# Hand-over from the first graph-attention layer (phase C) to the second (phase D): prologue work for graph groups 0 to 3 hoisted ahead of the last C steps on all engines

A Trainium2 kernel in raw Bass, reviewed for correctness before it was run.

## The reference

~~~python
import numpy as np
import jax
import jax.numpy as jnp
def _softmax(x, axis=-1):
    return jax.nn.softmax(x, axis=axis)
def _gelu(x):
    return jax.nn.gelu(x, approximate=True)
def _silu(x):
    return jax.nn.silu(x)
def _sigmoid(x):
    return jax.nn.sigmoid(x)
def _layernorm(x, axis=-1, eps=1e-05):
    m = jnp.mean(x, axis=axis, keepdims=True)
    v = jnp.var(x, axis=axis, keepdims=True)
    return (x - m) / jnp.sqrt(v + eps)
def _scatter_add(tgt, idx, src, axis=0):
    return tgt.at[idx].add(src)
def _segment_sum(src, seg, n):
    return jax.ops.segment_sum(src, seg, n)
kernel_name = 'mk_adj_seq_d2_adj_r2_edc3fb'
def setup_inputs(seed: int=0):
    np.random.seed(seed)
    _w = jnp.asarray
    def _rec_inputs():
        import jax
        import jax.numpy as jnp
        _gk = jax.random.key(seed)
        x = -0.0002928 + 1 * jax.random.normal(jax.random.fold_in(_gk, 1), (64, 128, 256), jnp.float32)
        _a = jax.random.bernoulli(jax.random.fold_in(_gk, 2), 0.015625, (64, 128, 128))
        _a = jnp.logical_or(_a, jnp.swapaxes(_a, -1, -2))
        _a = jnp.logical_or(_a, jnp.eye(128, dtype=bool))
        _af = _a.astype(jnp.float32)
        adj = _af
        return (x, adj)
    x, adj = _rec_inputs()
    def _L0_gnn_setup():
        import jax, jax.numpy as jnp
        import numpy as np
        import math
        D_MODEL = 256
        NHEAD = 8
        HEAD_DIM = D_MODEL // NHEAD
        LN_EPS = 1e-05
        def _layernorm(x, g, b):
            mu = jnp.mean(x, axis=-1, keepdims=True)
            var = jnp.mean(jnp.square(x - mu), axis=-1, keepdims=True)
            return (x - mu) * jax.lax.rsqrt(var + LN_EPS) * g + b
        key = jax.random.key(seed)
        ks = jax.random.split(key, 12)
        B, N, D = (4, 1024, D_MODEL)
        s = 1.0 / math.sqrt(D)
        inp = {'hidden': jax.random.normal(ks[0], (B, N, D), jnp.float32), 'adjacency': (jax.random.uniform(ks[1], (B, N, N)) > 0.98).astype(jnp.float32), 'Wq': jax.random.normal(ks[2], (D, D), jnp.float32) * s, 'bq': jnp.zeros((D,), jnp.float32), 'Wk': jax.random.normal(ks[3], (D, D), jnp.float32) * s, 'bk': jnp.zeros((D,), jnp.float32), 'Wv': jax.random.normal(ks[4], (D, D), jnp.float32) * s, 'bv': jnp.zeros((D,), jnp.float32), 'Wo': jax.random.normal(ks[5], (D, D), jnp.float32) * s, 'bo': jnp.zeros((D,), jnp.float32), 'g1': jnp.ones((D,), jnp.float32), 'b1': jnp.zeros((D,), jnp.float32), 'g2': jnp.ones((D,), jnp.float32), 'b2': jnp.zeros((D,), jnp.float32), 'Wf1': jax.random.normal(ks[6], (D, 4 * D), jnp.float32) * s, 'bf1': jnp.zeros((4 * D,), jnp.float32), 'Wf2': jax.random.normal(ks[7], (4 * D, D), jnp.float32) * (1.0 / math.sqrt(4 * D)), 'bf2': jnp.zeros((D,), jnp.float32)}
        return inp
    _L0_gnn_all = _L0_gnn_setup()
    _L0_gnn_in = {k: v for k, v in _L0_gnn_all.items() if k in ('Wq', 'bq', 'Wk', 'bk', 'Wv', 'bv', 'Wo', 'bo', 'g1', 'b1', 'g2', 'b2', 'Wf1', 'bf1', 'Wf2', 'bf2')}
    del _L0_gnn_all
    def _L1_gnn_setup():
        import jax, jax.numpy as jnp
        import numpy as np
        EPS = 1e-06
        ALPHA = 0.2
        def layer_norm(x, g, b):
            mu = jnp.mean(x, axis=-1, keepdims=True)
            var = jnp.mean(jnp.square(x - mu), axis=-1, keepdims=True)
            return (x - mu) * jax.lax.rsqrt(var + EPS) * g + b
        def graph_attention(x, bias, W, a_src, a_dst):
            B, N, D = x.shape
            H, Dh = a_src.shape
            h = jnp.einsum('bnd,dhk->bhnk', x, W.reshape(D, H, Dh))
            s = jnp.einsum('bhnk,hk->bhn', h, a_src)
            t = jnp.einsum('bhnk,hk->bhn', h, a_dst)
            e = jax.nn.leaky_relu(s[:, :, :, None] + t[:, :, None, :], ALPHA)
            e = e + bias[:, None, :, :]
            attn = jax.nn.softmax(e, axis=-1)
            out = jnp.einsum('bhij,bhjk->bhik', attn, h)
            return out.transpose(0, 2, 1, 3).reshape(B, N, H * Dh)
        key = jax.random.key(seed)
        ks = jax.random.split(key, 8)
        B, N, D, H = (2, 1024, 256, 8)
        Dh = D // H
        sc = 1.0 / np.sqrt(D)
        return {'x': jax.random.normal(ks[0], (B, N, D), jnp.float32), 'bias': jax.random.normal(ks[1], (B, N, N), jnp.float32), 'W1': jax.random.normal(ks[2], (D, D), jnp.float32) * sc, 'a_src1': jax.random.normal(ks[3], (H, Dh), jnp.float32) * sc, 'a_dst1': jax.random.normal(ks[4], (H, Dh), jnp.float32) * sc, 'g1': jnp.ones((D,), jnp.float32), 'b1': jnp.zeros((D,), jnp.float32), 'W2': jax.random.normal(ks[5], (D, D), jnp.float32) * sc, 'a_src2': jax.random.normal(ks[6], (1, D), jnp.float32) * sc, 'a_dst2': jax.random.normal(ks[7], (1, D), jnp.float32) * sc, 'g2': jnp.ones((D,), jnp.float32), 'b2': jnp.zeros((D,), jnp.float32)}
    _L1_gnn_all = _L1_gnn_setup()
    _L1_gnn_in = {k: v for k, v in _L1_gnn_all.items() if k in ('W1', 'a_src1', 'a_dst1', 'g1', 'b1', 'W2', 'a_src2', 'a_dst2', 'g2', 'b2')}
    del _L1_gnn_all
    return {'x': x, 'adj': adj, 'L0_gnn_Wq': _L0_gnn_in['Wq'], 'L0_gnn_bq': _L0_gnn_in['bq'], 'L0_gnn_Wk': _L0_gnn_in['Wk'], 'L0_gnn_bk': _L0_gnn_in['bk'], 'L0_gnn_Wv': _L0_gnn_in['Wv'], 'L0_gnn_bv': _L0_gnn_in['bv'], 'L0_gnn_Wo': _L0_gnn_in['Wo'], 'L0_gnn_bo': _L0_gnn_in['bo'], 'L0_gnn_g1': _L0_gnn_in['g1'], 'L0_gnn_b1': _L0_gnn_in['b1'], 'L0_gnn_g2': _L0_gnn_in['g2'], 'L0_gnn_b2': _L0_gnn_in['b2'], 'L0_gnn_Wf1': _L0_gnn_in['Wf1'], 'L0_gnn_bf1': _L0_gnn_in['bf1'], 'L0_gnn_Wf2': _L0_gnn_in['Wf2'], 'L0_gnn_bf2': _L0_gnn_in['bf2'], 'L1_gnn_W1': _L1_gnn_in['W1'], 'L1_gnn_a_src1': _L1_gnn_in['a_src1'], 'L1_gnn_a_dst1': _L1_gnn_in['a_dst1'], 'L1_gnn_g1': _L1_gnn_in['g1'], 'L1_gnn_b1': _L1_gnn_in['b1'], 'L1_gnn_W2': _L1_gnn_in['W2'], 'L1_gnn_a_src2': _L1_gnn_in['a_src2'], 'L1_gnn_a_dst2': _L1_gnn_in['a_dst2'], 'L1_gnn_g2': _L1_gnn_in['g2'], 'L1_gnn_b2': _L1_gnn_in['b2']}
def reference(x, adj, L0_gnn_Wq, L0_gnn_bq, L0_gnn_Wk, L0_gnn_bk, L0_gnn_Wv, L0_gnn_bv, L0_gnn_Wo, L0_gnn_bo, L0_gnn_g1, L0_gnn_b1, L0_gnn_g2, L0_gnn_b2, L0_gnn_Wf1, L0_gnn_bf1, L0_gnn_Wf2, L0_gnn_bf2, L1_gnn_W1, L1_gnn_a_src1, L1_gnn_a_dst1, L1_gnn_g1, L1_gnn_b1, L1_gnn_W2, L1_gnn_a_src2, L1_gnn_a_dst2, L1_gnn_g2, L1_gnn_b2):
    import jax
    import jax.numpy as jnp
    def _L0_gnn_ref(hidden, adjacency, Wq, bq, Wk, bk, Wv, bv, Wo, bo, g1, b1, g2, b2, Wf1, bf1, Wf2, bf2):
        import jax, jax.numpy as jnp
        import numpy as np
        import math
        D_MODEL = 256
        NHEAD = 8
        HEAD_DIM = D_MODEL // NHEAD
        LN_EPS = 1e-05
        def _layernorm(x, g, b):
            mu = jnp.mean(x, axis=-1, keepdims=True)
            var = jnp.mean(jnp.square(x - mu), axis=-1, keepdims=True)
            return (x - mu) * jax.lax.rsqrt(var + LN_EPS) * g + b
        B, N, D = hidden.shape
        H, Hd = (NHEAD, HEAD_DIM)
        normed = _layernorm(hidden, g1, b1)
        q = (normed @ Wq + bq).reshape(B, N, H, Hd).transpose(0, 2, 1, 3)
        k = (normed @ Wk + bk).reshape(B, N, H, Hd).transpose(0, 2, 1, 3)
        v = (normed @ Wv + bv).reshape(B, N, H, Hd).transpose(0, 2, 1, 3)
        logits = jnp.einsum('bhnd,bhmd->bhnm', q, k) / math.sqrt(Hd)
        adj = adjacency[:, None, :, :]
        logits = logits + (2.0 * adj - 1.0)
        weights = jax.nn.softmax(logits, axis=-1)
        weights = weights * (0.25 + 0.75 * adj)
        weights = weights / jnp.maximum(weights.sum(axis=-1, keepdims=True), 1e-06)
        attended = jnp.einsum('bhnm,bhmd->bhnd', weights, v)
        attended = attended.transpose(0, 2, 1, 3).reshape(B, N, D)
        hidden = hidden + attended @ Wo + bo
        h2 = _layernorm(hidden, g2, b2)
        ff = jax.nn.gelu(h2 @ Wf1 + bf1, approximate=False) @ Wf2 + bf2
        return hidden + ff
    def _L1_gnn_ref(x, bias, W1, a_src1, a_dst1, g1, b1, W2, a_src2, a_dst2, g2, b2):
        import jax, jax.numpy as jnp
        import numpy as np
        EPS = 1e-06
        ALPHA = 0.2
        def layer_norm(x, g, b):
            mu = jnp.mean(x, axis=-1, keepdims=True)
            var = jnp.mean(jnp.square(x - mu), axis=-1, keepdims=True)
            return (x - mu) * jax.lax.rsqrt(var + EPS) * g + b
        def graph_attention(x, bias, W, a_src, a_dst):
            B, N, D = x.shape
            H, Dh = a_src.shape
            h = jnp.einsum('bnd,dhk->bhnk', x, W.reshape(D, H, Dh))
            s = jnp.einsum('bhnk,hk->bhn', h, a_src)
            t = jnp.einsum('bhnk,hk->bhn', h, a_dst)
            e = jax.nn.leaky_relu(s[:, :, :, None] + t[:, :, None, :], ALPHA)
            e = e + bias[:, None, :, :]
            attn = jax.nn.softmax(e, axis=-1)
            out = jnp.einsum('bhij,bhjk->bhik', attn, h)
            return out.transpose(0, 2, 1, 3).reshape(B, N, H * Dh)
        attn_in = layer_norm(x, g1, b1)
        attn = graph_attention(attn_in, bias, W1, a_src1, a_dst1) + x
        attn_in2 = layer_norm(attn, g2, b2)
        out = graph_attention(attn_in2, bias, W2, a_src2, a_dst2) + attn
        return out
    x = _L0_gnn_ref(x, adj, L0_gnn_Wq, L0_gnn_bq, L0_gnn_Wk, L0_gnn_bk, L0_gnn_Wv, L0_gnn_bv, L0_gnn_Wo, L0_gnn_bo, L0_gnn_g1, L0_gnn_b1, L0_gnn_g2, L0_gnn_b2, L0_gnn_Wf1, L0_gnn_bf1, L0_gnn_Wf2, L0_gnn_bf2)
    x = _L1_gnn_ref(x, adj, L1_gnn_W1, L1_gnn_a_src1, L1_gnn_a_dst1, L1_gnn_g1, L1_gnn_b1, L1_gnn_W2, L1_gnn_a_src2, L1_gnn_a_dst2, L1_gnn_g2, L1_gnn_b2)
    return x
_drawn_inputs = setup_inputs
def setup_inputs(seed=0):
    import zlib
    import numpy as np
    out = dict(_drawn_inputs(seed))
    spreads = {'L0_gnn_bq': (0.0, 0.304),
     'L0_gnn_bk': (0.0, 0.8),
     'L0_gnn_bv': (0.0, 0.1),
     'L0_gnn_bo': (0.0, 0.1),
     'L0_gnn_g1': (1.0, 0.2),
     'L0_gnn_b1': (0.0, 0.1),
     'L0_gnn_g2': (1.0, 0.2),
     'L0_gnn_b2': (0.0, 0.1),
     'L0_gnn_bf1': (0.0, 0.1),
     'L0_gnn_bf2': (0.0, 0.1),
     'L1_gnn_g1': (1.0, 0.2),
     'L1_gnn_b1': (0.0, 0.1),
     'L1_gnn_g2': (1.0, 0.2),
     'L1_gnn_b2': (0.0, 0.1)}
    factors = {'L1_gnn_a_src1': 5.222, 'L1_gnn_a_src2': 3.045}
    for name, (base, spread) in spreads.items():
        noise = np.random.default_rng([zlib.crc32(name.encode()), seed]).standard_normal(out[name].shape)
        drawn = base * np.exp(spread * noise) if base else spread * noise
        out[name] = jnp.asarray(drawn.astype(out[name].dtype))
    for name, factor in factors.items():
        out[name] = (out[name] * factor).astype(out[name].dtype)
    return out
~~~

## The kernel before

This version passed the check below.

Parts that the change does not touch are left out, as marked.

~~~python
from contextlib import ExitStack
import concourse.bass as bass
from concourse import mybir
F32 = mybir.dt.float32
F32R = mybir.dt.float32r
ALU = mybir.AluOpType
ACT = mybir.ActivationFunctionType
AX = mybir.AxisListType.X
P = 128
D = 256
KT = D // P
G = 4
W4 = G * P
H = 8
HD = D // H
HA = HD + 1
FF = 4 * D
FT = FF // P
LOGIT_SCALE = HD ** -0.5
LOG_3_4 = -0.2876820724517809
ROW_LIMIT = 4.6e28
HEAD_GROUPS = ((0, 3), (3, 3), (6, 2))
FACTOR_SHIFT = 40.0
RATIO_LIMIT = 5.5e34
FACTOR_LIMIT = 6.4e17
# ... lines 26 to 29 left out
def build(nc, x, adj, wq, bq, wk, bk, wv, bv, wo, bo, g1, b1, g2, b2, wf1, bf1, wf2, bf2,
          w1, as1, ad1, lg1, lb1, w2, as2, ad2, lg2, lb2, out):
    NG = x.shape[0]
    NC = NG // G
    assert x.shape[1:] == (P, D) and NC >= 4 and NC % 2 == 0
    adj_kept = nc.dram_tensor("adj_kept", [NC, P, G * P], F32, kind="Internal").ap()
    ctx = ExitStack()
    with ctx:
        def sb(name, shape, dt=F32):
            return ctx.enter_context(nc.sbuf_tensor(name, shape, dt))
        def sem(name):
            return ctx.enter_context(nc.semaphore(name))
# ... lines 42 to 78 left out
        REGION = 60 * 1024
# ... lines 80 to 154 left out
        CA, CB, CC, CD = 0, NC, 2 * NC, 3 * NC
        BK = ctx.enter_context(nc.psum_tensor("BK", [P, 8, 512], F32))
        F = [BK[:, 6, :], BK[:, 7, :]]
        LE = BK[:, 0:4, :].rearrange("p r (q n) -> p r q n", n=P)
        O_ps = BK[:, 4, 0:H * HA].rearrange("p (h c) -> p h c", c=HA)
        ROWS_PS = F[1]
# ... lines 161 to 201 left out
        C_START, Y_START = 1, 16
        EPS = {CA: eps_l0, CB: eps_l0, CC: eps_l1, CD: eps_l1}
        def nm_count(c, first):
            return c if first == CA else c - (CC - NC)
        def xs(i, g):
# ... lines 207 to 232 left out
        def _(dve):
            def stats(c, i, g):
                dve.bn_stats(st[:, g, :], xs(i, g)).then_inc(ln_st, 1)
            def aggr(c):
                for g in range(G):
                    dve.bn_aggr(mv[:, g, :], st[:, g, :]).then_inc(ln_mv, 1)
            def normalise(c, i, graphs=range(G)):
                dve.wait_ge(ln_rs, c + 1)
                wait_for(dve, ln_t, c * KT)
                for g in graphs:
                    dve.tensor_scalar(xn[:, g, :], xs(i, g), mv[:, g, 0:1], rstd[:, g:g + 1],
                                      ALU.subtract, ALU.mult).then_inc(ln_xn, 1)
            def ln_lo(c):
                for kt in range(KT):
                    dve.wait_ge(ln_xh, c * KT + kt + 1)
                    dve.tensor_tensor(xl[:, kt, :], F[kt][:], xh[:, kt, :].bitcast(F32), ALU.subtract).then_inc(ln_xl, 1)
            def block_turn(c):
                dve.wait_ge(ln_xn, (c + 1) * G)
                wait_for(dve, ln_ld, (c - CB - 1) * 256)
                blocks = xn[:].rearrange("p g (b n) -> p b g n", n=32)
# ... lines 253 to 283 left out
            for g in range(G):
                stats(0, 0, g)
            dve.wait_ge(ln_st, G)
            aggr(0)
            setup_at["constants"] = steps[0]
            normalise(0, 0)
            dve.wait_ge(w_cols, 16 * len(first_cols))
            dve.wait_ge(w_qkv, 48)
            split("wq", 8)
# ... lines 293 to 304 left out
            def setup_biases():
                dve.wait_ge(w_late, 16 * (len(later_cols) + 2))
                dve.wait_ge(setup_pe, 2)
                done(dve.tensor_tensor(bo_bc[:], BK[:, 5, 0:D], bo_bc[:], ALU.add))
# ... lines 309 to 375 left out
            def setup_constants():
# ... lines 377 to 381 left out
                done(dve.tensor_copy(c1_bc[:], F[0][:, 0:D]))
                done(dve.tensor_copy(c2_bc[:], F[0][:, D:2 * D]))
                setup_at["all"] = steps[0]
            def adj_turn(half, par):
# ... lines 386 to 415 left out
            def a_stats(i, half, par, graphs):
# ... lines 417 to 424 left out
                for n in graphs:
                    stats(i + CA + 1, 0 if final else i + 1, n)
            def a_step(i, half, par):
                first, tail = (isinstance(i, int) and i == n for n in (0, NC))
                for pp in range(2):
# ... lines 430 to 459 left out
                    if pp == 0 and not tail:
                        a_stats(i, half, par, (2, 3))
                        dve.wait_ge(ln_st, (i + CA + 2) * G)
                    if back:
                        a_resid(*((i - 2, 2) if pp == 0 else (i - 1, 0)), s - 2)
                    if pp == 0 and not tail:
                        aggr(i + CA + 1)
            adj_turn(0, 0)
            chunks(dve, a_step)
# ... lines 469 to 474 left out
            def b_step(i, half, par):
                final = isinstance(i, int) and i == NC - 1
                c = CC if final else CB + 1 if i == 0 else i + CB + 2
                for f in range(FT):
                    if f == 1 and i != NC - 2:
                        dve.wait_ge(ln_st, (c + 1) * G)
                    if f == 6 and i == 0:
                        dve.wait_ge(ln_st, (CB + 3) * G)
                    dve.wait_ge(b_gh, i * FT + f + 1)
                    dve.tensor_tensor(gl[:, f, :], gf[f % 2][:], gh[:, f, :].bitcast(F32), ALU.subtract).then_inc(b_gl, 1)
                    if f == 0:
                        dve.wait_ge(*((b_x, G) if final else (a_x, (i + 2) * G)))
                        for g in range(G):
                            if i != NC - 2:
                                stats(c, c % NC, g)
                    if f == 1 and i != NC - 2:
                        aggr(c)
                    if final and f == 2:
                        setup_constants()
                    if f == 3 and (i == 0 or final):
                        normalise(c, c % NC)
                        if i == 0:
                            block_turn(c)
                    if f == 5 and i == 0:
                        for g in range(G):
                            stats(CB + 2, 2, g)
                    if f == 6 and i == 0:
                        aggr(CB + 2)
                    if final and f == 5:
                        dve.wait_ge(b_x, 3 * G)
                        dve.wait_ge(ln_mv, (CC + 1) * G)
                        for g in range(G):
                            stats(CC + 1, 1, g)
                    if final and f == 6:
                        dve.wait_ge(ln_st, (CC + 2) * G)
                        dve.wait_ge(ln_xn, (CC + 1) * G)
                        aggr(CC + 1)
                    if final and f == 7:
                        dve.wait_ge(ln_mv, (CC + 2) * G)
                        for g in range(G):
                            stats(CC + 2, 2, g)
                if final:
                    ln_lo(i + CB + 1)
                for g in range(G):
                    if g == 2 and not final:
                        turned_lo(i + CB + 1)
                        if i < NC - 2:
                            dve.wait_ge(ln_xl, (i + CB + 2) * KT)
                            normalise(i + CB + 2, i + 2)
                            block_turn(i + CB + 2)
                    if final and g == 1:
# ... lines 526 to 556 left out
            def far_stats(i):
                c = i + CC + 3
                wraps = isinstance(i, int) and i >= NC - 3
                nxt = i + 3 - NC if wraps else i + 3
                dve.wait_ge(ln_mv, c * G)
                if wraps:
                    dve.wait_ge(c_x, C_START + (nxt + 1) * G)
                for g in range(G):
                    stats(c, nxt, g)
            def lo_part(i, par):
                for kt in range(KT):
# ... lines 568 to 575 left out
            def c_recip(i, par):
                dve.wait_ge(c_ev, i * len(HEAD_GROUPS) + len(HEAD_GROUPS))
                wait_for(dve, c_att, i * G + C_START)
                dve.reciprocal(crec[:], o_sb[par][:].rearrange("p g (h c) -> p g h c", c=HA)[:, :, :, HD]).then_inc(c_rec, 1)
# ... lines 580 to 588 left out
            def d_scale(i, par):
# ... lines 590 to 592 left out
                for g in range(G):
                    dve.scalar_tensor_tensor(out=pp[0][:, g, :], in0=BK[:, 4 * par + g, 0:P], scalar=f_col[:, g:g + 1], in1=gts(i, g),
                                             op0=ALU.max, op1=ALU.mult).then_inc(d_pp, 1)
            def d_norms(i, half, par, first, last):
                if first == 0:
                    dve.wait_ge(y_out[par], half * 16 + Y_START)
                dve.wait_ge(d_o, i * G + last + 1)
                dve.reciprocal(crec[:, first:last + 1, 0:1], BK[:, 4 * par + first:4 * par + last + 1, D:D + 1]).then_inc(d_rec, 1)
                dve.wait_ge(d_rec, i * 3 + min(first, 2) + 1)
                for g in range(first, last + 1):
                    dve.wait_ge(d_xb, i * G + g + 1)
                    dve.scalar_tensor_tensor(out=y_sb[par][:, g, :], in0=BK[:, 4 * par + g, 0:D], scalar=crec[:, g, 0:1],
                                             in1=xs(i, g), op0=ALU.mult, op1=ALU.add).then_inc(d_y, 1)
            def d_lo(i, par, kt):
                dve.wait_ge(ln_xh, (i + CD) * KT + kt + 1)
                dve.tensor_tensor(xld[par][:, kt, :], ln_bank(i, par, kt), xhd[par][:, kt, :].bitcast(F32), ALU.subtract).then_inc(ln_xl, 1)
            def c1_step(i, half, par):
# ... lines 610 to 617 left out
                if back:
                    c_scale(i - 1, 2)
                    c_scale(i - 1, 3)
                dve.wait_ge(ln_st, (i + CC + 3) * G)
                dve.wait_ge(ln_nm, nm_count(i + CC + 1, CC))
                if back:
                    row_shifts(i)
                aggr(i + CC + 2)
                if back and not (isinstance(i, int) and i == 1):
                    c_recip(i - 2, par)
                if back:
                    c_scale(i - 1, 4)
                    c_scale(i - 1, 5)
                if back:
                    row_limits(i, par)
                if back:
                    c_scale(i - 1, 6)
                    c_scale(i - 1, 7)
                lo_part(i + 1, 1 - par)
                dve.wait_ge(c_bq, i + 1)
                hb_out(i, par, 0)
                far_stats(i)
            chunks(dve, b_step)
            dve.wait_ge(b_x, NG)
            looped(dve, c1_step, tail=4)
            last = (NC - 1) % 2
            hb_out(NC - 1, last, 1)
            for h in range(4):
                c_scale(NC - 1, h)
            c_recip(NC - 2, 1 - last)
            for h in range(4, H):
                c_scale(NC - 1, h)
            d_lo(1, 1, 0)
            d_lo(1, 1, 1)
            c_recip(NC - 1, last)
            def c2_step(i, half, par):
                at = i if isinstance(i, int) else 2
                back, old = at >= 1, at >= 2
                more, ahead, far = (not (isinstance(i, int) and i >= NC - n) for n in (1, 2, 3))
                older = (i - 2, half - 1, par)
                prev = (i - 1, half - (1 - par), 1 - par)
                if ahead:
                    dve.wait_ge(ln_nm, nm_count(i + CD + 1, CD))
                    dve.wait_ge(ln_st, (i + CD + 3) * G)
                if old:
                    d_norms(*older, 2, 3)
                if ahead:
                    aggr(i + CD + 2)
                if far:
                    dve.wait_ge(ln_mv, (i + CD + 3) * G)
                    stats(i + CD + 3, i + 3, 0)
                    stats(i + CD + 3, i + 3, 1)
                if back:
                    d_scale(i - 1, 1 - par)
                if far:
                    stats(i + CD + 3, i + 3, 2)
                    stats(i + CD + 3, i + 3, 3)
                d_bias(i, par)
                if back:
                    d_norms(*prev, 0, 0)
                if more and at >= 1:
                    d_lo(i + 1, 1 - par, 0)
                if i == 0:
                    d_cap(i)
                if back:
                    d_norms(*prev, 1, 1)
                if more and at >= 1:
                    d_lo(i + 1, 1 - par, 1)
            chunks(dve, c2_step)
            d_cap(NC - 1)
            d_norms(NC - 2, NC // 2 - 1, 0, 2, 3)
            d_scale(NC - 1, 1)
            d_norms(NC - 1, NC // 2 - 1, 1, 0, 0)
            d_norms(NC - 1, NC // 2 - 1, 1, 1, 1)
            d_norms(NC - 1, NC // 2 - 1, 1, 2, 3)
        @block.sync
        def _(sp):
# ... lines 695 to 709 left out
            def load_a(i, half, par):
# ... lines 711 to 719 left out
                if isinstance(i, int) and i == 1:
                    sp.wait_ge(w_cols, 16 * len(first_cols))
                    for w, name in ((wf1, "wf1"), (wf2, "wf2")):
                        sp.dma_start(stage[name][:], kp(w)).then_inc(w_ff, 16)
# ... lines 724 to 771 left out
        def _(pool):
# ... lines 773 to 782 left out
            for r in range(2):
                pool.memset(v_sb[r][:], 1.0).then_inc(s_clear, 1)
            def add_bias(i, first, bias, signal):
                for g in range(G):
                    if first == CD and g == 2 and i > 1:
                        pool_cap(i - 1)
                    pool.wait_ge(ln_xn, (i + first) * G + G)
                    pool.tensor_tensor(xs(i, g), xs(i, g), bias[:], ALU.add).then_inc(signal, 1)
            def pool_cap(i):
                pool.wait_ge(d_ex, i * 3 + 1)
                pool.tensor_scalar(b_row[:], b_row[:], ROW_LIMIT, None, ALU.min).then_inc(d_cp, 1)
            def setup_gain(name, gain_at):
                w = stage[name]
                pool.wait_ge(w_late, 16 * (len(later_cols) + 2))
                pool.tensor_tensor(scaled[name][:], w[:],
                                   cols[:, gain_at:gain_at + KT].unsqueeze(2).to_broadcast([P, KT, w.shape[2]]),
                                   ALU.mult).then_inc(setup_pool, 1)
            def setup_lo(name, from_stage, hi_step):
# ... lines 801 to 803 left out
                pool.tensor_tensor(lo[:, :, 0:n_out], (stage if from_stage else scaled)[name][:],
                                   hi[:, :, 0:n_out].bitcast(F32), ALU.subtract).then_inc(setup_pool, 1)
            def rstd_of(c, eps):
                pool.wait_ge(ln_mv, c * G + G)
                pool.tensor_tensor(ve[:], mv[:, :, 1], eps[:], ALU.add).then_inc(ln_ve, 1)
                pool.wait_ge(ln_ve, c + 1)
                pool.tensor_tensor(rstd[:], ve[:], neg_half[:], ALU.pow).then_inc(ln_rs, 1)
            def neg_mean_of(c, first):
                pool.wait_ge(ln_rs, c + 1)
                pool.tensor_tensor(ve[:], mv[:, :, 0], rstd[:], ALU.mult).then_inc(ln_mr, 1)
                pool.wait_ge(ln_mr, nm_count(c, first))
                pool.tensor_tensor(neg_mr[:], zero_g[:], ve[:], ALU.subtract).then_inc(ln_nm, 1)
                pool.wait_ge(ln_nm, nm_count(c, first))
            rstd_of(0, EPS[CA])
            for first, last in ((CA, NC - 1), (CB, NC - 1), (CC, NC - 1), (CD, NC - 1)):
                def norms(i, half, par, first=first):
                    final = isinstance(i, int) and i == NC - 1
                    if first == CC:
                        add_bias(i, CC, c1_bc, c_xb)
                        if not (isinstance(i, int) and i < 2):
                            residual_share(i - 2, par)
                    if first == CB:
                        add_bias(i, CB, bf2_bc, b_xb)
                    if first == CA and not (isinstance(i, int) and i == 0):
                        add_bias(i, CA, bo_bc, a_xb)
                    if first == CD:
                        add_bias(i, CD, c2_bc, d_xb)
                        if not (isinstance(i, int) and i >= NC - 2):
                            pool.wait_ge(ln_xn, (i + CD + 2) * G)
                            rstd_of(i + CD + 2, EPS[CD])
                            neg_mean_of(i + CD + 2, CD)
                    elif first == CC:
                        pool.wait_ge(ln_xn, (i + CC + 2) * G)
                        rstd_of(i + CC + 2, EPS[CC])
                        neg_mean_of(i + CC + 2, CC)
                    elif first == CB:
                        for c in ((CB + 1, CB + 2) if i == 0 else () if i == NC - 2 else (CC,) if i == NC - 1 else (i + CB + 2,)):
                            pool.wait_ge(ln_xn, c * G)
                            rstd_of(c, EPS[CC if c == CC else CB])
                    else:
                        pool.wait_ge(ln_xn, (i + first + 1) * G)
                        rstd_of(i + first + 1, EPS[first + NC] if final else EPS[first])
                        neg_mean_of(i + first + 1, first)
                    if first == CA and isinstance(i, int) and i == 0:
                        pool.wait_ge(w_ff, 32)
                        setup_gain("wf1", 10)
                        pool.wait_ge(setup_dve, setup_at["biases"])
                        add_bias(0, CA, bo_bc, a_xb)
                    if first == CA and isinstance(i, int) and i == 1:
                        setup_lo("wf1", False, 1)
# ... lines 854 to 868 left out
                                           o_sb[par][:, g, :].rearrange("p (h c) -> p h c", c=HA)[:, :, 0:HD],
                                           crec[:, g, :].unsqueeze(2).to_broadcast([P, H, HD]), ALU.mult).then_inc(c_att, 1)
                def residual_sum(i):
                    for g in range(G):
                        pool.wait_ge(c_xb, i * G + g + 1)
                        pool.wait_ge(c_att, i * G + g + 1 + C_START)
                        pool.tensor_tensor(xs(i, g), atc[:, g, :], xs(i, g), ALU.add).then_inc(c_x, 1)
                if first == CB:
                    pool.wait_ge(a_x, NG)
                    pool.memset(sd[:], 0.0).then_inc(d_clear, 1)
                    for r in range(2):
                        pool.memset(hc[r][:, :, D:D + 1], 1.0).then_inc(d_clear, 1)
                if first == CC:
                    pool.wait_ge(setup_dve, setup_at["all"])
                    pool.wait_ge(ln_xn, (CC + 1) * G)
                    rstd_of(CC + 1, EPS[CC])
                    neg_mean_of(CC + 1, CC)
                (looped if first == CC else chunks)(pool, norms)
                if first == CC:
                    residual_share(NC - 2, NC % 2)
                    residual_sum(NC - 2)
                    residual_share(NC - 1, (NC - 1) % 2)
                    residual_sum(NC - 1)
        @block.scalar
        def _(act):
            def load_columns(vectors, signal):
                for vec, at in vectors:
                    n = vec.shape[0] // P
                    with nc.allow_non_contiguous_dma("a vector as columns"):
                        act.dma_start(cols[:, at:at + n], vec.rearrange("(k p) -> p k", p=P)).then_inc(signal, 16)
            load_columns(first_cols, w_cols)
            for dst, r in ((bo_bc, bo), (bf2_bc, bf2)):
                act.dma_start(dst[:], r.partition_broadcast(P)).then_inc(w_late, 16)
            load_columns(later_cols, w_late)
            def setup_hi(name, from_stage, after_pool):
                act.wait_ge(setup_pool, after_pool)
                act.wait_ge(w_ff, 32)
                act.activation(whl[name][0][:, :, 0:stage[name].shape[2]], (stage if from_stage else scaled)[name][:],
                               ACT.Copy).then_inc(setup_act, 1)
            def ln_hi(c):
                for kt in range(KT):
                    act.wait_ge(ln_t, c * KT + kt + 1)
                    act.activation(xh[:, kt, :], F[kt][:], ACT.Copy).then_inc(ln_xh, 1)
# ... lines 912 to 937 left out
            def a_att_copy(s):
                act.wait_ge(a_at, s + 1)
                wait_for(act, a_wo, s)
                act.activation(att_t[:], AT_ps, ACT.Copy).then_inc(a_ac, 1)
            def normalise(i, first, graphs):
                if isinstance(i, int) and i == NC - 1:
                    if first == CD:
                        return
                    nxt = 0
                else:
                    nxt = i + 1
                c = i + first + 1
                act.wait_ge(ln_nm, nm_count(c, first))
                act.wait_ge(ln_t, c * KT)
                for g in graphs:
                    act.activation(xn[:, g, :], xs(nxt, g), ACT.Identity, scale=rstd[:, g:g + 1],
                                   bias=neg_mr[:, g:g + 1]).then_inc(ln_xn, 1)
            def a_step(i, half, par):
                first, tail = (isinstance(i, int) and i == n for n in (0, NC))
                for pp in range(2):
# ... lines 958 to 975 left out
                    if pp == 1 and not tail:
                        normalise(i, CA, (0, 1))
                    if not first:
                        a_exps(sp, 2)
# ... lines 980 to 992 left out
                    if not tail:
                        if pp == 0:
                            a_qk_out(i, par, 2)
                        else:
                            normalise(i, CA, (2, 3))
                            a_v_out(i, par, 1)
            act.wait_ge(s_ident, 6)
# ... lines 1000 to 1006 left out
            def b_step(i, half, par):
# ... lines 1008 to 1023 left out
                if isinstance(i, int) and i == NC - 1:
                    act.activation(warm[:], zero_g[:], ACT.Exp)
                    normalise(0, CC, range(G))
                    gt_out(0, 0, 0)
                    far_minima(0)
# ... lines 1029 to 1032 left out
            def c1_step(i, half, par):
                back = not (isinstance(i, int) and i == 0)
                if back:
                    normalise(i, CC, range(G))
                    far_minima(i)
                if back and not (isinstance(i, int) and i == 1):
                    c_out_copy(i - 2, par, 1)
                    c_out_copy(i - 2, par, 2)
                if back:
                    gt_out(i, half, par)
# ... lines 1043 to 1046 left out
                if back:
                    c_out_copy(i - 1, 1 - par, 0)
                inverse_rows(i, par, 1)
            def hi_part(i, par):
# ... lines 1051 to 1073 left out
            def d_hi(i, par, kt):
                act.wait_ge(ln_t, (i + CD) * KT + kt + 1)
                act.activation(xhd[par][:, kt, :], ln_bank(i, par, kt), ACT.Copy).then_inc(ln_xh, 1)
            def d_h_out(i, par, g):
# ... lines 1078 to 1091 left out
                act.activation(f_col[:], FC_ps[par], ACT.Copy).then_inc(d_fc, 1)
            def bq_out(i, par):
                act.wait_ge(r_t, i + 1)
                wait_for(act, c_o, (i - 1) * H)
                row = ROWS_PS[:].rearrange("p (g c) -> p g c", c=P)[:, :, 8:8 + H]
                act.activation(bq_sb[par][:], row, ACT.Copy).then_inc(c_bq, 1)
                act.activation(hb_view(par)[:, :, :, HD], row, ACT.Copy).then_inc(c_one, 1)
            def c_out_copy(i, par, k):
                first, heads = HEAD_GROUPS[k]
                if k == 0:
                    wait_for(act, c_att, (i - 1) * G + C_START)
                act.wait_ge(c_o, i * H + first + heads)
                act.activation(o_sb[par][:, :, first * HA:(first + heads) * HA],
                               BK[:, 4 + (par + k) % 2, 0:G * heads * HA].rearrange("p (g c) -> p g c", g=G), ACT.Copy).then_inc(c_ev, 1)
            act.activation(warm[:], zero_g[:], ACT.Gelu)
            act.wait_ge(a_x, NG)
            for r in range(2):
                act.wait_ge(adj_st[r], NC // 2 * 16)
            chunks(act, b_step)
            looped(act, c1_step)
            last = (NC - 1) % 2
            c_out_copy(NC - 2, 1 - last, 1)
            c_out_copy(NC - 2, 1 - last, 2)
            normalise(0, CD, range(G))
            c_out_copy(NC - 1, last, 0)
            d_hi(1, 1, 0)
            d_hi(1, 1, 1)
            c_out_copy(NC - 1, last, 1)
            c_out_copy(NC - 1, last, 2)
            act.wait_ge(d_clear, 3)
            def c2_step(i, half, par):
                back = not (isinstance(i, int) and i == 0)
                more = back and not (isinstance(i, int) and i == NC - 1)
                if back:
                    normalise(i, CD, (0, 1))
                d_h_out(i, par, 0)
                if back:
                    normalise(i, CD, (2,))
                d_h_out(i, par, 1)
                d_columns(i, par, 0)
                if back:
                    d_f_out(i - 1, 1 - par)
                    normalise(i, CD, (3,))
                d_h_out(i, par, 2)
                d_columns(i, par, 1)
                d_h_out(i, par, 3)
                if more:
                    d_hi(i + 1, 1 - par, 0)
                    d_hi(i + 1, 1 - par, 1)
# ... lines 1141 to 1144 left out
        def _(pe):
# ... lines 1146 to 1162 left out
            def ln_turn(c, banks=F):
                pe.wait_ge(ln_xn, c * G + G)
                for kt in range(KT):
                    for g in range(G):
# ... lines 1167 to 1173 left out
            def setup_projections():
                pe.wait_ge(w_cols, 16 * len(first_cols))
                pe.wait_ge(w_qkv, 48)
                for n, name in enumerate(("wq", "wk", "wv")):
# ... lines 1178 to 1185 left out
            def setup_biases():
                pe.wait_ge(setup_dve, setup_at["wide"])
                pe.wait_ge(w_out, 16)
                pe.wait_ge(w_ff, 32)
                pe.wait_ge(w_late, 16 * (len(later_cols) + 2))
                broadcast_row(BK[:, 5, 0:D], bv_wide, "wo")
                for m in range(FT):
# ... lines 1193 to 1347 left out
            def d_ln_turn(i, par, kt):
                pe.wait_ge(ln_xn, (i + CD) * G + G)
                pe.wait_ge(ln_xl, (i + CD) * KT)
                for g in range(G):
                    r = pe.transpose(ln_bank(i, par, kt)[:, g * P:(g + 1) * P], xn[:, g, kt * P:(kt + 1) * P], ident[:])
# ... lines 1353 to 1359 left out
            def row_turn(i, par):
# ... lines 1361 to 1363 left out
                r.then_inc(r_t, 1)
            def ratios(i, par, t):
                pe.wait_ge(r_inv[t], i + 1)
                wait_for(pe, c_pp, i * H + 4 * t)
# ... lines 1368 to 1372 left out
                m.then_inc(r_q, 1)
            def c_av(i, par, h):
                k = h // 3
                first, heads = HEAD_GROUPS[k]
                pe.wait_ge(c_pp, i * H + h + 1)
                if h == 0:
                    pe.wait_ge(c_hb, i * 2 + 2)
                    pe.wait_ge(c_one, i + 1)
                if h == first:
                    wait_for(pe, c_ev, i * len(HEAD_GROUPS) + (k - 1))
                for g in range(G):
                    at = (g * heads + h - first) * HA
# ... lines 1385 to 1394 left out
            def c1_step(i, half, par):
                back = not (isinstance(i, int) and i == 0)
                far = back and not (isinstance(i, int) and i == 1)
                if back:
                    pe.wait_ge(ln_xl, (i + CC) * KT + 2)
                    ratios(i - 1, 1 - par, 0)
                    pe.wait_ge(c_hb, i * 2)
                    c_st(i, 0, par)
                    c_st(i, 1, par)
                if far:
                    for h in range(4, H):
                        c_av(i - 2, par, h)
                if back:
                    ratios(i - 1, 1 - par, 1)
                c_h_out(0, par)
                c_h_out(1, par)
                if back:
                    c1_turn(i + 1)
                else:
                    pe.wait_ge(b_x, NG)
                row_turn(i, par)
                if back:
                    for h in range(4):
                        c_av(i - 1, 1 - par, h)
                pe.wait_ge(c_one, i + 1)
                c_h_out(2, par)
                c_h_out(3, par)
            pe.wait_ge(a_x, NG)
            pe.wait_ge(setup_act, 2)
            pe.wait_ge(setup_pool, 3)
            chunks(pe, b_step)
            pe.wait_ge(setup_act, 4)
            pe.wait_ge(setup_pool, 7)
            looped(pe, c1_step)
            last = (NC - 1) % 2
            pe.wait_ge(ln_xl, (CD + 1) * KT)
            ratios(NC - 1, last, 0)
            for h in range(4, H):
                c_av(NC - 2, 1 - last, h)
            ratios(NC - 1, last, 1)
            for h in range(4):
                c_av(NC - 1, last, h)
            pe.wait_ge(c_hb, NC * 2)
            d_ln_turn(1, 1, 0)
            d_ln_turn(1, 1, 1)
            for h in range(4, H):
                c_av(NC - 1, last, h)
            def d_h_hi(i, par, g):
                hi, lo = whl["w2"]
                dst, n = BK[:, 4 * par + g, 0:D + 2], slice(g * P, (g + 1) * P)
                pe.wait_ge(ln_xh, (i + CD) * KT + KT)
                wait_for(pe, d_y, (i - 2) * G + (g + 1))
                for kt in range(KT):
                    pe.matmul(dst, xhd[par][:, kt, n], hi[:, kt, :], start=(kt == 0), stop=False)
                    pe.matmul(dst, xhd[par][:, kt, n], lo[:, kt, :], start=False, stop=False)
            def d_h_lo(i, par, g):
                hi = whl["w2"][0]
                dst, n = BK[:, 4 * par + g, 0:D + 2], slice(g * P, (g + 1) * P)
                for kt in range(KT):
                    pe.wait_ge(ln_xl, (i + CD) * KT + kt + 1)
                    r = pe.matmul(dst, xld[par][:, kt, n], hi[:, kt, :], start=False, stop=(kt == KT - 1))
                r.then_inc(d_h, 1)
            def d_h_pair(i, par, g):
                d_h_hi(i, par, g)
                d_h_hi(i, par, g + 1)
                d_h_lo(i, par, g)
                d_h_lo(i, par, g + 1)
            def d_turn(i, par):
                pe.wait_ge(d_sd, i * 2 + 2)
                pe.wait_ge(d_hc, i * G + 3)
                for k in range(2):
                    r = pe.transpose(T_ps[par][:, k * P:(k + 1) * P], sd[:, k, :], ident[:])
                r.then_inc(d_t, 1)
            def d_outer(i, par):
                pe.wait_ge(d_cp, i + 1)
                pe.wait_ge(d_ex, i * 3 + 3)
                pe.wait_ge(d_hc, i * G + G)
                if not (isinstance(i, int) and i == NC - 1):
                    pe.wait_ge(ln_xl, (i + CD + 1) * KT + KT)
                for g in range(G):
                    row = slice(g * 32, g * 32 + 1)
                    r = pe.matmul(BK[:, 4 * par + g, 0:P], e_row[row, :], b_row[row, :], start=True, stop=True, tile_position=(g * 32, 0))
                r.then_inc(d_q, 1)
                pe.matmul(FC_ps[par], f_row[:], ident[:, 0:P:32], start=True, stop=True).then_inc(d_ft, 1)
            def d_av(i, par, g):
                pe.wait_ge(d_pp, i * G + g + 1)
                pe.matmul(BK[:, 4 * par + g, 0:D + 1], pp[0][:, g, :], hc[par][:, g, :], start=True, stop=True).then_inc(d_o, 1)
            def c2_step(i, half, par):
                back = not (isinstance(i, int) and i == 0)
                more = back and not (isinstance(i, int) and i == NC - 1)
                d_h_pair(i, par, 0)
                if back:
                    d_outer(i - 1, 1 - par)
                d_h_pair(i, par, 2)
                if back:
                    d_av(i - 1, 1 - par, 0)
                d_turn(i, par)
                if more:
                    d_ln_turn(i + 1, 1 - par, 0)
                    d_ln_turn(i + 1, 1 - par, 1)
                if back:
                    for g in range(1, G):
                        d_av(i - 1, 1 - par, g)
            pe.wait_ge(c_pp, NC * H)
            pe.wait_ge(c_ev, NC * len(HEAD_GROUPS))
            pe.wait_ge(d_clear, 3)
            chunks(pe, c2_step)
            d_outer(NC - 1, last)
            for g in range(G):
                d_av(NC - 1, last, g)
_INS = ['x', 'adj', 'L0_gnn_Wq', 'L0_gnn_bq', 'L0_gnn_Wk', 'L0_gnn_bk', 'L0_gnn_Wv', 'L0_gnn_bv', 'L0_gnn_Wo', 'L0_gnn_bo',
        'L0_gnn_g1', 'L0_gnn_b1', 'L0_gnn_g2', 'L0_gnn_b2', 'L0_gnn_Wf1', 'L0_gnn_bf1', 'L0_gnn_Wf2', 'L0_gnn_bf2',
        'L1_gnn_W1', 'L1_gnn_a_src1', 'L1_gnn_a_dst1', 'L1_gnn_g1', 'L1_gnn_b1',
        'L1_gnn_W2', 'L1_gnn_a_src2', 'L1_gnn_a_dst2', 'L1_gnn_g2', 'L1_gnn_b2']
def kernel(**inputs):
    import numpy as _np
    import concourse.bacc as _bacc
    from concourse import mybir as _mybir
    from concourse.bass_utils import run_bass_kernel_spmd as _run
    nc = _bacc.Bacc("TRN2", target_bir_lowering=False, num_devices=1)
    arrays, args = {}, []
    for name in _INS:
        a = _np.ascontiguousarray(inputs[name])
        arrays[f"in_{name}_dram"] = a
        args.append(nc.dram_tensor(f"in_{name}_dram", a.shape, _mybir.dt.from_np(a.dtype), kind="ExternalInput").ap())
    args.append(nc.dram_tensor("out_0_dram", inputs["x"].shape, _mybir.dt.float32, kind="ExternalOutput").ap())
# ... lines 1521 to 1524 left out
~~~

## The change

The change fills the bubble between the looped C phase and the unrolled D phase. The layer-norm statistics and bias add that D's step 0 used to do are issued while the last C heads are still being scaled and copied out. The transposes of D's group 1 move ahead of the second half of the last ratios, and step 0 of D drops the work already done. The PE also waits for the last C copies only when D first needs banks 4 and 5, at step 1.

~~~diff
--- before.py
+++ after.py
@@ -643,34 +643,40 @@
             last = (NC - 1) % 2
             hb_out(NC - 1, last, 1)
             for h in range(4):
                 c_scale(NC - 1, h)
+            dve.wait_ge(ln_nm, nm_count(CD + 1, CD))
+            dve.wait_ge(ln_st, (CD + 3) * G)
+            aggr(CD + 2)
             c_recip(NC - 2, 1 - last)
             for h in range(4, H):
                 c_scale(NC - 1, h)
             d_lo(1, 1, 0)
             d_lo(1, 1, 1)
+            dve.wait_ge(ln_mv, (CD + 3) * G)
+            for g in range(G):
+                stats(CD + 3, 3, g)
             c_recip(NC - 1, last)
             def c2_step(i, half, par):
                 at = i if isinstance(i, int) else 2
                 back, old = at >= 1, at >= 2
                 more, ahead, far = (not (isinstance(i, int) and i >= NC - n) for n in (1, 2, 3))
                 older = (i - 2, half - 1, par)
                 prev = (i - 1, half - (1 - par), 1 - par)
-                if ahead:
+                if ahead and i > 0:
                     dve.wait_ge(ln_nm, nm_count(i + CD + 1, CD))
                     dve.wait_ge(ln_st, (i + CD + 3) * G)
                 if old:
                     d_norms(*older, 2, 3)
-                if ahead:
+                if ahead and i > 0:
                     aggr(i + CD + 2)
-                if far:
+                if far and i > 0:
                     dve.wait_ge(ln_mv, (i + CD + 3) * G)
                     stats(i + CD + 3, i + 3, 0)
                     stats(i + CD + 3, i + 3, 1)
                 if back:
                     d_scale(i - 1, 1 - par)
-                if far:
+                if far and i > 0:
                     stats(i + CD + 3, i + 3, 2)
                     stats(i + CD + 3, i + 3, 3)
                 d_bias(i, par)
                 if back:
@@ -825,9 +831,9 @@
                     if first == CB:
                         add_bias(i, CB, bf2_bc, b_xb)
                     if first == CA and not (isinstance(i, int) and i == 0):
                         add_bias(i, CA, bo_bc, a_xb)
-                    if first == CD:
+                    if first == CD and i > 0:
                         add_bias(i, CD, c2_bc, d_xb)
                         if not (isinstance(i, int) and i >= NC - 2):
                             pool.wait_ge(ln_xn, (i + CD + 2) * G)
                             rstd_of(i + CD + 2, EPS[CD])
@@ -886,8 +892,12 @@
                 (looped if first == CC else chunks)(pool, norms)
                 if first == CC:
                     residual_share(NC - 2, NC % 2)
                     residual_sum(NC - 2)
+                    add_bias(0, CD, c2_bc, d_xb)
+                    pool.wait_ge(ln_xn, (CD + 2) * G)
+                    rstd_of(CD + 2, EPS[CD])
+                    neg_mean_of(CD + 2, CD)
                     residual_share(NC - 1, (NC - 1) % 2)
                     residual_sum(NC - 1)
         @block.scalar
         def _(act):
@@ -1109,14 +1119,14 @@
                 act.wait_ge(adj_st[r], NC // 2 * 16)
             chunks(act, b_step)
             looped(act, c1_step)
             last = (NC - 1) % 2
+            normalise(0, CD, range(G))
             c_out_copy(NC - 2, 1 - last, 1)
             c_out_copy(NC - 2, 1 - last, 2)
-            normalise(0, CD, range(G))
-            c_out_copy(NC - 1, last, 0)
             d_hi(1, 1, 0)
             d_hi(1, 1, 1)
+            c_out_copy(NC - 1, last, 0)
             c_out_copy(NC - 1, last, 1)
             c_out_copy(NC - 1, last, 2)
             act.wait_ge(d_clear, 3)
             def c2_step(i, half, par):
@@ -1426,19 +1436,17 @@
             pe.wait_ge(setup_act, 4)
             pe.wait_ge(setup_pool, 7)
             looped(pe, c1_step)
             last = (NC - 1) % 2
+            for h in range(4, H):
+                c_av(NC - 2, 1 - last, h)
             pe.wait_ge(ln_xl, (CD + 1) * KT)
             ratios(NC - 1, last, 0)
-            for h in range(4, H):
-                c_av(NC - 2, 1 - last, h)
-            ratios(NC - 1, last, 1)
-            for h in range(4):
-                c_av(NC - 1, last, h)
             pe.wait_ge(c_hb, NC * 2)
             d_ln_turn(1, 1, 0)
             d_ln_turn(1, 1, 1)
-            for h in range(4, H):
+            ratios(NC - 1, last, 1)
+            for h in range(H):
                 c_av(NC - 1, last, h)
             def d_h_hi(i, par, g):
                 hi, lo = whl["w2"]
                 dst, n = BK[:, 4 * par + g, 0:D + 2], slice(g * P, (g + 1) * P)
@@ -1481,8 +1489,10 @@
                 pe.matmul(BK[:, 4 * par + g, 0:D + 1], pp[0][:, g, :], hc[par][:, g, :], start=True, stop=True).then_inc(d_o, 1)
             def c2_step(i, half, par):
                 back = not (isinstance(i, int) and i == 0)
                 more = back and not (isinstance(i, int) and i == NC - 1)
+                if i == 1:
+                    pe.wait_ge(c_ev, NC * len(HEAD_GROUPS))
                 d_h_pair(i, par, 0)
                 if back:
                     d_outer(i - 1, 1 - par)
                 d_h_pair(i, par, 2)
@@ -1495,9 +1505,8 @@
                 if back:
                     for g in range(1, G):
                         d_av(i - 1, 1 - par, g)
             pe.wait_ge(c_pp, NC * H)
-            pe.wait_ge(c_ev, NC * len(HEAD_GROUPS))
             pe.wait_ge(d_clear, 3)
             chunks(pe, c2_step)
             d_outer(NC - 1, last)
             for g in range(G):
~~~

## The check

The check is the build for the chip, then a run in the instruction-level simulator with its race detector on. The run must end, and the outputs must be finite and agree with the reference within bounds. The ways it can end:

A. it passes
B. a data race: two accesses to the same memory (SBUF, PSUM or DRAM) that nothing orders, a PSUM bank conflict among them
C. a semaphore race: a wait that different increments can meet, or an increment or clear that is not ordered with a wait and can change what the wait sees
D. deadlock or hang: instructions wait on each other for ever, whether the build finds the cycle, the simulator stops, or the run times out
E. NaN or inf turns up in an output or on the way
F. wrong values: finite, but they differ from the reference by more than the check allows
G. a read of memory that was never written or still holds another tile's data, or an access out of bounds
H. the build refuses the kernel: no space, an operand or instruction that the hardware rules do not allow, or a check of the builder such as low-precision accumulation
I. the chip stops the program with an error

## The review, before the run

Numbers used: NC = 16, G = 4, KT = 2, CC = 32, CD = 48.

**PSUM.**
- Step 0 of D writes `BK[:, 4 * par + g, ...]` with par 0, which is banks 0-3. `pe.wait_ge(c_pp, NC * H)` still guards them.
- Banks 4 and 5 are first written by D at step 1, where `c_ev` is now awaited.
- In `d_h_pair(1, ...)`, the lo matmuls of the first pair wait for `ln_xl` up to 100, so banks 6 and 7 are free before the second pair.
- `ln_bank` is not shown. The old order already ran `d_ln_turn(1, ...)` before heads 4-7 were scaled, so for group 1 it should not lie in banks 0-3.
- `c_av(15, 0)` waits `c_ev >= 44` and `c_av(15, 6)` waits 46. Both are met by the reordered copies.

**Deadlock.**
- ACT's early `normalise(0, CD, ...)` needs `ln_nm >= 33`, which the last C step on Pool supplies.
- DVE's `aggr(CD + 2)` needs `ln_nm >= 33` and `ln_st >= 204`. `far_stats(15)` supplies the latter.
- Pool's `rstd_of(CD + 2)` needs `ln_xn >= 200` and `ln_mv >= 204`. Both come from work that no longer sits behind Pool.
- No cycle found.

**DVE counts.** `stats(CD + 3, 3, g)` brings `ln_st` to 208, which step 1 awaits. Steps from 1 on keep their old numbers.

**SBUF.** `xhd[1]` is written earlier than before relative to `ratios(15, 1)`. Whether it shares storage with a C buffer is not visible.

**Pool, the least trusted place.** The guard became `if first == CD and i > 0:`, but it heads a chain: `elif first == CC:`, `elif first == CB:`, `else:`. For `first == CD`, `i == 0`, the first three tests are false, so step 0 is not skipped. It runs the branch meant for phase A:

`pool.wait_ge(ln_xn, (i + first + 1) * G)`, then `rstd_of(i + first + 1, ...)` and `neg_mean_of(i + first + 1, first)`, with c = 49.

Index 49 was already handled by the last C step and 50 by the new prologue. On entry, `ln_ve` and `ln_rs` stand at 51, and `ln_mr` and `ln_nm` at 34. Every wait in the extra pass is therefore already satisfied:
- `ve` is written, then `pool.wait_ge(ln_ve, c + 1)` asks for 50, so the `pow` reads `ve` without waiting for its writer.
- `neg_mean_of(49)` asks for `ln_rs >= 50`, so it reads `rstd` and overwrites `ve` while the `pow` may be in flight.
- `ln_mr >= 33` is also stale, so `neg_mr` is formed from an unawaited `ve`.

Other engines collide with the same pass:
- DVE at step 1 runs `aggr(CD + 3)` into `mv` after `ln_nm >= 34`, which the genuine pass for 50 gave. Nothing orders it after Pool's extra reads of `mv`.
- ACT's `normalise(1, CD, ...)` reads `rstd` and `neg_mr` after the same 34, while Pool's extra pass rewrites both.

The four counters then stay one ahead for the rest of phase D. `rstd_of(51)` waits `ln_ve >= 52`, which the extra pass already gave. DVE and ACT at step 2 wait `ln_nm >= 35`, also given early. From there ACT may use group 2's statistics for group 3, and DVE may overwrite `mv` before Pool reads it.

Extra increments only loosen waits, so nothing hangs. The code builds, because `EPS[CD]` exists. If `mv` still holds group 2's statistics, the extra pass recomputes the same numbers. The values may therefore survive, but the unordered accesses do not. The four counters are incremented by Pool alone in program order, so a memory race is likelier to be reported than a semaphore race.

A: 4%, B: 82%, C: 5%, D: 2%, E: 1%, F: 4%, G: 1%, H: 1%, I: 0%

Forecast: B

## The result

The version failed with a data race.

~~~text
RaceCondition: Single-core race (core 0)
READ(mv) without proper synchronization with prior op WRITE(mv) which is DVE instruction #1587, but this READ is only synchronized with DVE instructions through #1583.
Prior Instruction I-3157 : DVE BNStatsAggregate wait:S[ln_st]>=208 out=[dt.float32@mv_set:[[8, 128], [1, 2]]] in=[dt.float32@st_set:[[24, 128], [1, 6]]]  update:S[ln_mv]++1
Current Instruction I-5401 :  PL TensorTensor wait:S[ln_mv]>=200 out=[dt.float32@ve_set:[[4, 128], [1, 4]]] in=[dt.float32@mv_set+1:[[8, 128], [2, 4]], dt.float32@eps_l1_set:[[4, 128], [1, 4]]] op=AluOpType.add  update:S[ln_ve]++1
~~~

## The repair

A later version passed the same check. Against the failing version:

~~~diff
--- before.py
+++ after.py
@@ -673,18 +673,20 @@
                     dve.wait_ge(ln_mv, (i + CD + 3) * G)
                     stats(i + CD + 3, i + 3, 0)
                     stats(i + CD + 3, i + 3, 1)
                 if back:
                     d_scale(i - 1, 1 - par)
                 if far and i > 0:
                     stats(i + CD + 3, i + 3, 2)
                     stats(i + CD + 3, i + 3, 3)
                 d_bias(i, par)
+                if at == 1:
+                    dve.wait_ge(c_att, NC * G + C_START)
                 if back:
                     d_norms(*prev, 0, 0)
                 if more and at >= 1:
                     d_lo(i + 1, 1 - par, 0)
                 if i == 0:
                     d_cap(i)
                 if back:
                     d_norms(*prev, 1, 1)
                 if more and at >= 1:
@@ -818,27 +820,29 @@
                 pool.wait_ge(ln_rs, c + 1)
                 pool.tensor_tensor(ve[:], mv[:, :, 0], rstd[:], ALU.mult).then_inc(ln_mr, 1)
                 pool.wait_ge(ln_mr, nm_count(c, first))
                 pool.tensor_tensor(neg_mr[:], zero_g[:], ve[:], ALU.subtract).then_inc(ln_nm, 1)
                 pool.wait_ge(ln_nm, nm_count(c, first))
             rstd_of(0, EPS[CA])
             for first, last in ((CA, NC - 1), (CB, NC - 1), (CC, NC - 1), (CD, NC - 1)):
                 def norms(i, half, par, first=first):
                     final = isinstance(i, int) and i == NC - 1
+                    if first == CD and i == 0:
+                        return
                     if first == CC:
                         add_bias(i, CC, c1_bc, c_xb)
                         if not (isinstance(i, int) and i < 2):
                             residual_share(i - 2, par)
                     if first == CB:
                         add_bias(i, CB, bf2_bc, b_xb)
                     if first == CA and not (isinstance(i, int) and i == 0):
                         add_bias(i, CA, bo_bc, a_xb)
-                    if first == CD and i > 0:
+                    if first == CD:
                         add_bias(i, CD, c2_bc, d_xb)
                         if not (isinstance(i, int) and i >= NC - 2):
                             pool.wait_ge(ln_xn, (i + CD + 2) * G)
                             rstd_of(i + CD + 2, EPS[CD])
                             neg_mean_of(i + CD + 2, CD)
                     elif first == CC:
                         pool.wait_ge(ln_xn, (i + CC + 2) * G)
                         rstd_of(i + CC + 2, EPS[CC])
                         neg_mean_of(i + CC + 2, CC)
~~~

## Which parts matter

Each of these was run through the same check:

- only the part of the repair at lines 682 to 682 (from `if back:`) of the failing version: failed with a data race, as before
- only the part of the repair at lines 827 to 827 (from `if first == CC:`) of the failing version: failed with a data race ("RaceCondition: Single-core race (core 0) / WRITE(crec_131) without proper synchronization with prior op READ(crec_131) which is Pool instruction #510, but this WRITE is only synchronized with Pool instructions through #509. / Prior Instruction I-5377 :  PL TensorTensor wait:S[c_x]>=61 out=[dt.float32@atc_120_set:[[1024, 128], [1, 256]]] in=[dt.float32@o_sb1_109_set:[[1056, 128], [33, 8], [1, 32]], dt.float32@crec_131_set:[[32, 128], [1, 8], [0, 32]]] op=AluOpType.mult  update:S[c_att]++1")
- only the part of the repair at lines 835 to 835 (from `if first == CD and i > 0:`) of the failing version: failed with a data race, as before
- the repair without its part at lines 682 to 682 (from `if back:`) of the failing version: failed with a data race ("RaceCondition: Single-core race (core 0) / WRITE(crec_131) without proper synchronization with prior op READ(crec_131) which is Pool instruction #510, but this WRITE is only synchronized with Pool instructions through #509. / Prior Instruction I-5377 :  PL TensorTensor wait:S[c_x]>=61 out=[dt.float32@atc_120_set:[[1024, 128], [1, 256]]] in=[dt.float32@o_sb1_109_set:[[1056, 128], [33, 8], [1, 32]], dt.float32@crec_131_set:[[32, 128], [1, 8], [0, 32]]] op=AluOpType.mult  update:S[c_att]++1")
- the repair without its part at lines 827 to 827 (from `if first == CC:`) of the failing version: failed with a data race, as before
- the repair without its part at lines 835 to 835 (from `if first == CD and i > 0:`) of the failing version: passed the check

## Why

With NC = 16, G = 4 and CD = 48, the change moved Pool's D-step-0 work into the prologue and meant step 0 of `norms` to do nothing. It did this by changing the guard to `if first == CD and i > 0:`. That line heads a chain, `elif first == CC:`, `elif first == CB:`, `else:`. For `first == CD` and `i == 0` all three tests are false, so step 0 runs the `else` branch: `rstd_of(i + first + 1, ...)` and `neg_mean_of(i + first + 1, first)` with c = 49.

The tool's two instructions follow from this.

- The reader waits for `ln_mv >= 200`, which is `c * G + G` for c = 49. It adds `eps_l1` to `mv[:, :, 1]`, so it is the first instruction of an `rstd_of(49)`. The last C step's own `rstd_of(49)` stands before the increment of `ln_nm` to 34, which the writer awaits, so the reader is the one in the stray pass.
- The writer waits for `ln_st >= 208`, which is `(i + CD + 3) * G` for i = 1. It is the start of `aggr(CD + 3)` in DVE's step 1.

DVE reaches that write after `ln_nm >= nm_count(50, CD) = 34`. The hoisted `neg_mean_of(CD + 2, CD)` now supplies 34, in Pool's order before `residual_share(NC - 1, ...)`, `residual_sum(NC - 1)` and the stray pass. DVE can therefore overwrite `mv` while Pool still has the stray read to come. Pool's wait of 200 (204 in the hoisted pass) covers aggregates 49 and 50, not 51. That is the reported unordered pair.

The hoist also opened a second race, which the run of the early `return` alone exposes. `residual_share(15)` reads `crec`. The wait of 61 on `c_x` and the operand `o_sb1` fit group 15, since 15 * 4 + `C_START` = 61. The next printed DVE write to `crec` in code order after `c_recip(NC - 1, last)` is the reciprocal in `d_norms(*prev, 0, 0)` at step 1.

Before the change, the increment of `ln_nm` to 34 was issued after `residual_sum(NC - 1)`, whose own waits on `c_att` covered all of those reads. The wait therefore ordered `crec` as a side effect. After the hoist, the same number 34 is reached before `residual_share(NC - 1, ...)`. The wait on `d_xb` comes after the reciprocal, and the `add_bias` that meets it was hoisted too.

Two parts of the repair are needed.

- The early `return` for `first == CD and i == 0` removes the stray pass. Without it, the run fails as before. Alone, it moves the failure to `crec`.
- `dve.wait_ge(c_att, NC * G + C_START)` waits for 65, the last of group 15's four reads. Without it, the run fails on `crec`. Alone, the run fails as before.

Both are cures. One deletes work already done; the other waits on the counter that the readers of `crec` raise.

Restoring `if first == CD:` does nothing here: the repair without it passed. Once step 0 has returned, `i > 0` is always true. Alone it also failed as before.

The evidence does not settle whether the values would have been wrong, since the run stopped at the race. The excerpt does not print the current instruction of the `crec` message, so naming the reciprocal rests on code order. Further races from `ln_ve`, `ln_rs`, `ln_mr` and `ln_nm` standing one ahead were not reported.

## On a chip

It could do harm, depending on timing: the stray pass may form `rstd` and `neg_mr` from another group's statistics while ACT reads them, and the reciprocal may replace `crec` before Pool has used it. This rests on the code and on the Trainium skill's "Trainium Architecture — The Big Picture", which says engines run in parallel and that unsynchronised access to the same memory is a real hazard; no run on a chip is shown.

## The review in hindsight

The forecast was right and so was the cause. The deciding step was reading the whole chain below the changed guard: "For `first == CD`, `i == 0`, the first three tests are false, so step 0 is not skipped." The review then computed c = 49 and named the very pair that the tool reported, `aggr(CD + 3)` against Pool's extra reads of `mv`, with `ln_nm >= 34` as the wait that does not protect them.

It missed the second race, on `crec`. The place where it stopped short is "Steps from 1 on keep their old numbers." That is true, but it does not ask what each number still orders: the number 34 is kept, but its increment now comes before `residual_share(NC - 1, ...)` in Pool's stream. The printed lines show it: the `crec[:, g, :]` operand ending in `.then_inc(c_att, 1)`, and `d_norms`, whose reciprocal into `crec` precedes its wait on `d_xb`. The review had no entry for `crec` or `c_att`, so removing the stray pass alone, as its findings suggest, would still have failed.

## What to carry to other kernels

When a condition is added to the head of an `if`/`elif`/`else` chain, follow the excluded case to the branch it now reaches; an early return skips the whole body, a narrowed head test does not. When an instruction that raises a semaphore is hoisted, list everything it is moved past on that engine: a wait with the same number no longer covers those accesses by itself. Check each buffer that was ordered only by such a side effect, and give it a wait on a counter that those readers or writers themselves raise. After one race is fixed, look for others, since the first report can hide them.
